# A change to a kernel

A Trainium2 kernel in raw Bass. Each change is traced through the code before it is run; then its result is given, and at the end why.

## The inputs

From the reference program:

~~~python
kernel_name = 'mk_gps_d4_gnn_r16_1f8160'
~~~

The reference program's inputs, by name, type and shape:

~~~text
x: float32 [3125, 256]
src: int32 [50000]
dst: int32 [50000]
edge_weight: float32 [50000]
L0_gnn_W: float32 [256, 256]
L0_gnn_att_src: float32 [4, 64]
L0_gnn_att_dst: float32 [4, 64]
L0_gnn_bias: float32 [256]
L0_gnn_gamma: float32 [256]
L0_gnn_beta: float32 [256]
L0_mix_w_qkv: float32 [256, 768]
L0_mix_b_qkv: float32 [768]
L0_mix_kln_g: float32 [32]
L0_mix_kln_b: float32 [32]
L0_mix_vln_g: float32 [32]
L0_mix_vln_b: float32 [32]
L0_mix_w1: float32 [256, 256]
L0_mix_b1: float32 [256]
L0_mix_w2: float32 [256, 256]
L0_mix_b2: float32 [256]
L0_ffn_gate_w: float32 [256, 8]
L0_ffn_gate_b: float32 [8]
L0_ffn_W1: float32 [8, 256, 512]
L0_ffn_b1: float32 [8, 512]
L0_ffn_W2: float32 [8, 512, 256]
L0_ffn_b2: float32 [8, 256]
L1_gnn_c1_w1: float32 [256, 256]
L1_gnn_c1_b1: float32 [256]
L1_gnn_c1_w2: float32 [256, 256]
L1_gnn_c1_b2: float32 [256]
L1_gnn_c1_g: float32 [256]
L1_gnn_c1_b: float32 [256]
L1_gnn_bn1_g: float32 [256]
L1_gnn_bn1_b: float32 [256]
L1_gnn_c2_w1: float32 [256, 256]
L1_gnn_c2_b1: float32 [256]
L1_gnn_c2_w2: float32 [256, 256]
L1_gnn_c2_b2: float32 [256]
L1_gnn_c2_g: float32 [256]
L1_gnn_c2_b: float32 [256]
L1_gnn_bn2_g: float32 [256]
L1_gnn_bn2_b: float32 [256]
L1_mix_W_qkv: float32 [256, 384]
L1_mix_W_out: float32 [128, 256]
L1_mix_b_out: float32 [256]
L1_ffn_Wg: float32 [256, 8]
L1_ffn_bg: float32 [8]
L1_ffn_bias: float32 [8]
L1_ffn_W1: float32 [8, 256, 512]
L1_ffn_b1: float32 [8, 512]
L1_ffn_W2: float32 [8, 512, 256]
L1_ffn_b2: float32 [8, 256]
L2_gnn_W: float32 [256, 256]
L2_gnn_att_src: float32 [8, 32]
L2_gnn_att_dst: float32 [8, 32]
L2_gnn_bias: float32 [256]
L2_gnn_gamma: float32 [256]
L2_gnn_beta: float32 [256]
L2_mix_W_qkv: float32 [256, 768]
L2_mix_b_qkv: float32 [768]
L2_mix_W_out: float32 [256, 256]
L2_mix_b_out: float32 [256]
L2_ffn_attention_mask: float32 [8, 1, 1, 256]
L2_ffn_wr: float32 [256, 1]
L2_ffn_br: float32 [1]
L2_ffn_w1: float32 [256, 1024]
L2_ffn_b1: float32 [1024]
L2_ffn_w2: float32 [1024, 256]
L2_ffn_b2: float32 [256]
L3_gnn_W1: float32 [256, 512]
L3_gnn_b1: float32 [512]
L3_gnn_W2: float32 [512, 512]
L3_gnn_b2: float32 [512]
L3_gnn_W3: float32 [512, 256]
L3_gnn_b3: float32 [256]
L3_mix_wq: float32 [256, 256]
L3_mix_wk: float32 [256, 256]
L3_mix_wv: float32 [256, 256]
L3_mix_wo: float32 [256, 256]
L3_mix_bo: float32 [256]
L3_mix_ln_k_g: float32 [64]
L3_mix_ln_k_b: float32 [64]
L3_mix_ln_v_g: float32 [64]
L3_mix_ln_v_b: float32 [64]
L3_ffn_Wr: float32 [256, 8]
L3_ffn_br: float32 [8]
L3_ffn_ln_g: float32 [8, 256]
L3_ffn_ln_b: float32 [8, 256]
L3_ffn_W1: float32 [8, 256, 1024]
L3_ffn_b1: float32 [8, 1024]
L3_ffn_W2: float32 [8, 1024, 256]
L3_ffn_b2: float32 [8, 256]
~~~

## The kernel

This version passes the check below. Parts that the changes do not touch are left out, as marked.

~~~python
import numpy as np
import concourse.bass as bass
from concourse import mybir
from contextlib import ExitStack
F32 = mybir.dt.float32
BF16 = mybir.dt.bfloat16
U16 = mybir.dt.uint16
I32 = mybir.dt.int32
ALU = mybir.AluOpType
ACT = mybir.ActivationFunctionType
AX = mybir.AxisListType.X
N, D, E = 3125, 256, 50000
P, T = 125, 25
# ... lines 14 to 26 left out
    def put(self, name, *key, by=1):
        v = self.value[name] = self.value.get(name, 0) + by
        assert v < 32000, name
        if key:
            self.steps[key] = (name, v)
        return self.sem(name), by
    def land(self, name, *key):
        return self.put(name, *key, by=16)
    def of(self, *key):
        name, v = self.steps.get(key, ("none", 1))
        return self.sem(name), v
# ... lines 38 to 41 left out
        self.aps, self.where = aps, {}
# ... lines 43 to 47 left out
    def take(self, *key, lo=0, hi=8):
        n = self.n[lo, hi] = self.n.get((lo, hi), 0) + 1
        i = lo + n % (hi - lo)
        before, self.held[i], self.where[key] = self.held[i], key, i
        return self.aps[i], before
    def of(self, *key):
        return self.aps[self.where.get(key, 0)]
# ... lines 55 to 62 left out
def bcast(v, n, k=1):
    s = list(v.shape)
    return v.unsqueeze(k).broadcast_to(s[:k] + [n] + s[k:])
def rows(v, n):
    return v.rearrange("(t p) f -> p t f", p=n)
def program(nc, inp, out):
    ctx = ExitStack()
    book = Book(lambda name: ctx.enter_context(nc.semaphore(name)))
    put, land, of, last = book.put, book.land, book.of, book.last
    arena = ctx.enter_context(nc.sbuf_tensor("arena", [128, WORDS], F32))
    banks = Banks([ctx.enter_context(nc.psum_tensor(f"bank{i}", [128, 512], F32)) for i in range(8)])
    def at(off, *dims, p=P, dt=F32):
        n = int(np.prod(dims))
        words = n if dt in (F32, I32) else (n + 1) // 2
        assert off + words <= WORDS, (off, words)
        v = arena[0:p, off:off + words]
        if dt != F32:
            v = v.bitcast(dt)
            v = v[:, 0:n]
        if len(dims) == 2:
            v = v.rearrange("p (a b) -> p a b", a=dims[0])
        elif len(dims) == 3:
            v = v.rearrange("p (a b c) -> p a b c", a=dims[0], b=dims[1])
        return v
    def dd(name, shape, dt=F32):
        return nc.dram_tensor(name, shape, dt, kind="Internal").ap()
# ... lines 89 to 102 left out
    X = at(X0, T, D)
    XN = at(XN0, T, D)
    XT = at(S0, 2, N, p=128)
    ident = at(K0, 128, p=128)
    ones = at(K0 + 128, 128, p=128)
# ... lines 108 to 110 left out
    tri = at(K0 + 520, 125)
# ... lines 112 to 328 left out
        for ps, before in pair:
# ... lines 330 to 559 left out
    def l3_mix_act(e):
# ... lines 561 to 580 left out
        for ci, (n0, w) in enumerate(CH):
# ... lines 582 to 587 left out
            for k in range(2):
# ... lines 589 to 591 left out
                e.activation(m3rc[ci % 2][:, k, 0:w], banks.of(g, "r", ci, k)[:, 0:w], ACT.Copy).then_inc(
# ... lines 593 to 601 left out
    def l3_mix_dve(e):
        g = "m3"
        def spread(u):
# ... lines 605 to 607 left out
            e.tensor_reduce(s2, tv, AX, ALU.add).then_inc(*put("heads_v", g, "summed", u))
# ... lines 609 to 648 left out
    def l1_mix_pe(e):
# ... lines 650 to 663 left out
        for t in range(T):
# ... lines 665 to 670 left out
            e.transpose(ps[0:P, 0:128], m1kT[:, t * P:(t + 1) * P], ident[:, :]).then_inc(*put("mix_p", g + "k", "mm", t))
        yield 220
        ps, before = banks.take(g, "ctx", **HIGH)
# ... lines 674 to 706 left out
    def l1_mix_act(e):
        g = "m1"
        for ci, (n0, w) in enumerate(CH):
            e.wait_ge(*of(g, "kmm", ci))
            e.activation(m1kT[:, n0:n0 + w], banks.of(g, "kT", ci)[:, 0:w], ACT.Copy).then_inc(
                *put("mix_s", g, "kT", ci))
        e.wait_ge(*of("c1a", "table"))
        for t in range(T):
            e.wait_ge(*of(g + "v", "mm", t))
            e.activation(m1vN[:, t, :], banks.of(g + "v", "out", t)[0:P, 0:128], ACT.Copy).then_inc(
                *put("mix_s", g + "v", "out", t))
            if t == 8:
                e.wait_ge(*of(g, "max"))
                e.activation(m1kT, m1kT, ACT.Exp, bias=m1sm[:, 0:1], accum_out=m1sm[:, 1:2]).then_inc(
                    *put("mix_s", g, "exp"))
        for t in range(T):
            e.wait_ge(*of(g + "k", "mm", t))
            e.activation(m1kN[:, t, :], banks.of(g + "k", "out", t)[0:P, 0:128], ACT.Copy).then_inc(
                *put("mix_s", g + "k", "out", t))
        for ci, (n0, w) in enumerate(CH):
# ... lines 727 to 730 left out
            e.activation(m1qc[i][:, 0:w], banks.of(g, "q", ci)[:, 0:w], ACT.Copy).then_inc(*put("mix_s", g, "q", ci))
# ... lines 732 to 734 left out
            e.activation(m1oc[i][:, 0:w], banks.of(g, "o", ci)[:, 0:w], ACT.Copy).then_inc(*put("mix_s", g, "o", ci))
    def l1_mix_dve(e):
        g = "m1"
        for ci, (n0, w) in enumerate(CH):
            yield 8 * ci + 4
            e.wait_ge(*of(g, "kT", ci))
            e.tensor_reduce(m1sm[:, 4 + ci:5 + ci], m1kT[:, n0:n0 + w], AX, ALU.max).then_inc(*put("mix_v"))
        yield 60
        e.wait_ge(*last("mix_v"))
        e.tensor_reduce(m1sm[:, 0:1], m1sm[:, 4:4 + len(CH)], AX, ALU.max, negate=True).then_inc(*put("mix_v", g, "max"))
# ... lines 745 to 784 left out
    def l2_mix_sp(e):
        e.dma_start(m2W, mat(inp["L2_mix_W_qkv"])).then_inc(*land("mix_w"))
        e.dma_start(m2b, inp["L2_mix_b_qkv"][0:512].partition_broadcast(P)).then_inc(*land("mix_w"))
        e.dma_start(m2bv, inp["L2_mix_b_qkv"][512:768].partition_broadcast(128)).then_inc(*land("mix_w"))
# ... lines 789 to 791 left out
    def l2_mix_pe(e):
        g, acc = "m2", {}
        def keys(b):
# ... lines 795 to 801 left out
            for j in range(5):
# ... lines 803 to 812 left out
                e.matmul(acc[2][0:1, 0:D], ones[0:P, 0:1], m2sq[t % 5], start=(t == 0), stop=(t == T - 1)).then_inc(
# ... lines 814 to 867 left out
    def l2_mix_act(e):
        g = "m2"
        def keys(b):
            ts = range(5 * b, 5 * b + 5)
            for t in ts:
# ... lines 873 to 876 left out
                e.activation(m2v[:, t % 10, 0:D], banks.of(g + "v", "out", t)[0:P, 0:D], ACT.Copy).then_inc(
# ... lines 878 to 897 left out
        def queries(ci):
# ... lines 899 to 909 left out
            for j in range(n):
                yield c_q(ci) + 28 + j
                e.wait_ge(*last("mix_s"))
                e.activation(m2junk, q[j], ACT.Square, accum_out=ss[:, j:j + 1]).then_inc(*put("mix_s", g, "qsum", ci))
# ... lines 914 to 916 left out
            for j in range(n):
                yield c_q(ci) + 39 + j
                e.wait_ge(*of(g, "qscale", ci))
                e.activation(q[j], q[j], ACT.Copy, scale=sc[:, j:j + 1]).then_inc(*put("mix_s", g, "qn", n0 // P + j))
            for kk in range(2):
# ... lines 922 to 925 left out
                e.activation(m2qT[ci % 2][:, kk, 0:w], banks.of(g, "turned", ci, kk)[:, 0:w], ACT.Copy).then_inc(
# ... lines 927 to 935 left out
    def l2_mix_dve(e):
        g = "m2"
        def begin():
            yield 0
            e.memset(m2v[:, :, D], 1.0).then_inc(*put("mix_v", g, "ones"))
# ... lines 941 to 1038 left out
    def settle(e, ins, sem, *key):
        ins.then_inc(*put(sem, *key))
        e.wait_ge(*last(sem))
# ... lines 1042 to 1090 left out
    def moe_sp(e, m):
        g = m.g
        def begin():
            for t0 in range(0, T, 5):
                e.dma_start(rows(SUM[0:N, :], P)[:, t0:t0 + 5, :], X[:, t0:t0 + 5, :]).then_inc(*land("moe_z", g, "empty"))
        if m.affine:
            begin()
        for t0 in range(0, T, 5):
# ... lines 1099 to 1101 left out
            e.dma_start(rows(XNT[0:N, :], P)[:, t0:t0 + 5, :], XN[:, t0:t0 + 5, :]).then_inc(*land("moe_t", g, "table"))
# ... lines 1103 to 1119 left out
        for i, t0 in enumerate(range(0, T, 5)):
# ... lines 1121 to 1124 left out
            else:
                e.dma_start(X[:, t0:t0 + 5, :], rows(SUM[0:N, :], P)[:, t0:t0 + 5, :]).then_inc(
# ... lines 1127 to 1129 left out
    def moe_pool(e, m):
# ... lines 1131 to 1141 left out
        e.wait_ge(*of(g, "rows"))
# ... lines 1143 to 1154 left out
    def moe_pe(e, m):
        g = m.g
        e.wait_ge(*of(g, "picked"))
        for key, lhs in (("R", upper), ("TO", ones[0:P, 0:P])):
# ... lines 1159 to 1163 left out
        ps, before = banks.take(g, "rows_")
# ... lines 1165 to 1244 left out
    def moe_dve(e, m):
# ... lines 1246 to 1248 left out
        ps = banks.of(g, "logits")[0:P, 0:200].rearrange("p (t e) -> p t e", e=8)
# ... lines 1250 to 1284 left out
        for i in range(1, 8):
            settle(e, e.tensor_tensor(m.st[:, i:i + 1], m.st[:, i - 1:i], m.tl[:, i - 1:i], ALU.add), "moe_v")
        for i in range(1, 8):
            settle(e, e.scalar_tensor_tensor(out=m.ei, in0=kj, scalar=m.st[:, i:i + 1], in1=m.ei, op0=ALU.is_ge,
# ... lines 1289 to 1291 left out
        settle(e, e.scalar_tensor_tensor(out=m.R, in0=bcast(m.st, T), scalar=float(SLOTS), in1=m.R, op0=ALU.mult,
                                         op1=ALU.add), "moe_v")
        for i, pick in enumerate((m.sel, m.o1)):
            for v, dst in ((m.R, m.sl), (m.cw, m.wi)):
                settle(e, e.tensor_tensor(m.TM, pick, v, ALU.mult), "moe_v")
                settle(e, e.tensor_reduce(dst[:, i, :], m.TM, AX, ALU.add), "moe_v")
        settle(e, e.tensor_scalar(m.shi, m.sl, 1.0 / 128, -127.0 / 256, ALU.mult, ALU.add), "moe_v")
        settle(e, e.tensor_scalar(m.shi, m.shi, MAGIC, None, ALU.add), "moe_v")
        settle(e, e.tensor_scalar(m.shi, m.shi, MAGIC, None, ALU.subtract), "moe_v")
        settle(e, e.scalar_tensor_tensor(out=m.slo, in0=m.shi, scalar=-128.0, in1=m.sl, op0=ALU.mult, op1=ALU.add), "moe_v")
        shi, slo, wi = (v.rearrange("p i t -> p (i t)") for v in (m.shi, m.slo, m.wi))
        e.wait_ge(*of(g, "table"))
        e.tensor_tensor(m.lo1, bcast(iota128[0:P, :], 2 * T), bcast(slo, 128, 2), ALU.is_equal).then_inc(*put("moe_v"))
        e.tensor_tensor(m.hi1, bcast(iota128[0:P, 0:64], 2 * T), bcast(shi, 64, 2), ALU.is_equal).then_inc(*put("moe_v"))
# ... lines 1306 to 1312 left out
        for i in range(2):
            e.wait_ge(*last("moe_v"))
            settle(e, e.tensor_tensor(m.wrest, m.wrest if i else m.wi, m.wb[i], ALU.subtract), "moe_v")
            e.tensor_copy(m.wb[i + 1], m.wrest).then_inc(*put("moe_v"))
        ps = banks.of(g, "rows_")
        e.wait_ge(*of(g, "partmm", 1))
        e.tensor_scalar(m.rno, ps[:, 0:64], 1.0, None, ALU.subtract).then_inc(*put("moe_v"))
        e.wait_ge(*last("moe_v"))
        settle(e, e.scalar_tensor_tensor(out=m.rid, in0=ps[:, 64:128], scalar=float(P), in1=m.rno, op0=ALU.mult, op1=ALU.add),
               "moe_v")
# ... lines 1323 to 1325 left out
        settle(e, e.tensor_scalar(m.rid[:, 0:NT], second, float(N), 128.0, ALU.is_ge, ALU.mult), "moe_v")
        settle(e, e.tensor_tensor(second, second, m.rid[:, 0:NT], ALU.add), "moe_v")
        settle(e, e.tensor_copy(m.ridi, m.rno), "moe_v", g, "rows")
# ... lines 1329 to 1383 left out
    def l2_ffn_sp(e):
# ... lines 1385 to 1387 left out
        e.dma_start(f2row, row_of(0, 0, N).partition_broadcast(P)).then_inc(*land("row", "f2", "row"))
    def l2_ffn_pe(e):
        g = "f2"
        e.wait_ge(*of(g, "loads"))
        ps, before = banks.take(g, "wT")
# ... lines 1393 to 1395 left out
        e.transpose(ps[0:T, 0:P], f2wN, ident[0:P, 0:P]).then_inc(*put("half_p", g, "wTmm"))
# ... lines 1397 to 1426 left out
    def l2_ffn_dve(e):
# ... lines 1428 to 1437 left out
        for ci, (n0, w) in enumerate(CH):
            t0, t1 = n0 // P, (n0 + w) // P
            for t in range(t0, t1):
                sc, lo, hi = f2wN[:, t:t + 1], t * P, (t + 1) * P
                e.wait_ge(*last("half_v"))
                if t:
                    e.tensor_scalar(f2jk[:, 0:lo], f2row[:, 0:lo], sc, None, ALU.is_ge, ALU.add,
                                    accum_out=f2r[:, 0, t:t + 1]).then_inc(*put("half_v"))
                e.wait_ge(*last("half_v"))
                e.tensor_scalar(f2jk[:, lo:N], f2row[:, lo:N], sc, None, ALU.is_gt, ALU.add,
                                accum_out=f2r[:, 1, t:t + 1]).then_inc(*put("half_v"))
                e.wait_ge(*last("half_v"))
                e.scalar_tensor_tensor(out=f2jk[:, lo:hi], in0=f2row[:, lo:hi], scalar=sc, in1=tri, op0=ALU.is_equal,
                                       op1=ALU.mult, accum_out=f2r[:, 2, t:t + 1]).then_inc(*put("half_v"))
# ... lines 1452 to 1463 left out
                                       op1=ALU.add).then_inc(*put("half_v", g, "x", "done", t))
    KC = 416
    NB, PB = 400, 40
    ROWS = KC // 4
    eidx, edl, ew = at(Q0, KC, p=128, dt=I32), at(Q0 + 416, KC, p=128), at(Q0 + 832, KC, p=128)
    etid, etidi = at(Q0 + 1248, KC, p=128), at(Q0 + 1664, KC, p=128, dt=I32)
    efirst = at(Q0 + 2080, KC, p=128)
    sRf, sRb = at(Q0 + 2496, 512, p=ROWS), at(Q0 + 3008, 512, p=ROWS)
    sB = [at(Q0 + 3520 + ROWS * i, ROWS, p=8) for i in range(4)]
    ncnt, nempty, ndinv = at(Q0 + 3936, T), at(Q0 + 3961, T), at(Q0 + 3986, T)
    J128 = at(Q0 + 4011, 128, p=128)
    eTK = at(Q0 + 4139, KC, p=T, dt=BF16)
    iotaL, iotaP = at(Q0 + 4347, P, p=128), at(Q0 + 4472, 1, p=128)
    J104 = J128[0:ROWS, 128 - ROWS:128]
    VAL = at(42000, NB, 6, p=128)
    ADR = at(44400, NB, p=128, dt=I32)
    p0 = XN0
    pSI, pDI = at(p0, NB, dt=I32), at(p0 + 400, NB, dt=I32)
    pT, pL, pW = at(p0 + 800, NB), at(p0 + 1200, NB), at(p0 + 1600, NB)
    pSLOT, pC1 = at(p0 + 2500, NB), at(p0 + 2900, NB)
    pSLOT_K = at(p0 + 2500, KC, p=128)
# ... lines 1485 to 1503 stand in the diff
        e.iota(iotaL.bitcast(I32), pattern=[[1, P]], base=0, channel_multiplier=0).then_inc(*put("prep_g"))
        e.iota(iotaP.bitcast(I32), pattern=[[1, 1]], base=0, channel_multiplier=1).then_inc(*put("prep_g"))
        e.iota(ADR, pattern=[[SPARE, NB]], base=128 * KC - P, channel_multiplier=1).then_inc(*put("prep_g"))
        e.iota(etidi, pattern=[[1, KC]], base=0, channel_multiplier=0).then_inc(*put("prep_g", "p", "iotas"))
        e.memset(J128, 0.0).then_inc(*put("prep_g"))
# ... lines 1509 to 1521 stand in the diff
                e.wait_ge(*of("p", "moved", b - 8))
            e.indirect_dma_start(out=REC[:, :], out_offset=bass.IndirectOffsetOnAxis(ap=ADR[:, b:b + 1], axis=0),
                                 in_=VAL[:, b, :], in_offset=None).then_inc(*land("sort%d" % (b % 8), "p", "moved", b))
        for i in range(8):
            e.wait_ge(*of("p", "moved", NB - 1 - i))
    def edges_sp(e):
        e.dma_start(pDI, inp["dst"].rearrange("(p b) -> p b", b=NB)).then_inc(*land("edges", "p", "targets"))
        e.dma_start(pSI, inp["src"].rearrange("(p b) -> p b", b=NB)).then_inc(*land("edges"))
        e.dma_start(pW, inp["edge_weight"].rearrange("(p b) -> p b", b=NB)).then_inc(
            *land("edges", "p", "edges"))
        e.dma_start(X, rows(inp["x"], P)).then_inc(*land("x", "x"))
    def prep_sp(e):
# ... lines 1534 to 1559 stand in the diff
                e.wait_ge(*of("p", "lifts"))
            for q in range(4):
# ... lines 1562 to 1587 stand in the diff
                               start=True, stop=True)
            ins.then_inc(*put("prep_p", "p", "pairsmm", n))
    def prep_act(e):
        for i in range(3):
# ... lines 1592 to 1636 stand in the diff
        for c, src in ((5, pDI), (2, pW), (0, pSI)):
# ... lines 1638 to 1654 stand in the diff
                e.wait_ge(*of("p", "histmm", c - 2))
            elif c == 0:
# ... lines 1657 to 1664 stand in the diff
        settle(e, e.tensor_scalar(pNCH, banks.of("p", "tot")[:, 0:T], 1.0 / 128, 127.0 / 256, ALU.mult, ALU.add), "prep_v",
               "p", "tot")
        settle(e, e.tensor_scalar(pNCH, pNCH, MAGIC, None, ALU.add), "prep_v")
        settle(e, e.tensor_scalar(pNCH, pNCH, MAGIC, None, ALU.subtract), "prep_v")
        settle(e, e.tensor_tensor_scan(pCS, ones[:, 0:T], pNCH, 0.0, ALU.mult, ALU.add), "prep_v")
        e.wait_ge(*of("p", "upmm"))
        settle(e, e.tensor_copy(pUP[0:P, :], banks.of("p", "up")[0:P, 0:T]), "prep_v", "p", "up")
# ... lines 1672 to 1728 stand in the diff
        settle(e, e.tensor_scalar(etid, pSLOT_K, pCS[:, 0:1], None, ALU.is_ge), "prep_v")
        for t in range(1, T - 1):
            settle(e, e.scalar_tensor_tensor(out=etid, in0=pSLOT_K, scalar=pCS[:, t:t + 1], in1=etid, op0=ALU.is_ge,
                                             op1=ALU.add), "prep_v")
        settle(e, e.tensor_scalar(eTK, etid[0:T, :], iotaP[0:T, :], None, ALU.is_equal), "prep_v", "p", "tiles")
    r0 = XN0
    rREC = at(r0, KC, 6, p=128)
    rDST, rPREV, rNEXT = (at(r0 + 2496 + 512 * i, 512, p=ROWS) for i in range(3))
    rROW = [at(r0 + 4032 + 256 * i, 512, p=ROWS, dt=BF16) for i in range(3)]
    rNEb = at(r0 + 4800, KC, p=128)
    rB = [at(r0 + 5216 + 8 * i, 8, p=ROWS) for i in range(4)]
    rEDGE = at(r0 + 5256, 2, p=1)
    def order_sp(e):
        e.dma_start(rREC.rearrange("p k c -> p (k c)"), REC[0:128 * KC, :].rearrange("(p k) c -> p (k c)", p=128)).then_inc(
            *land("order", "o", "rec"))
        e.wait_ge(*of("o", "edge"))
        e.dma_start(DSTR[:, 0:1], rEDGE[:, 0:1]).then_inc(*land("order_e"))
        e.dma_start(DSTR[:, 512 * ROWS + 1:512 * ROWS + 2], rEDGE[:, 1:2]).then_inc(*land("order_e"))
        e.wait_ge(*of("o", "row", 3))
        e.dma_start(DSTR[:, 1:512 * ROWS + 1].rearrange("o (r j) -> (o r) j", j=512), rDST).then_inc(
            *land("order_e", "o", "dst"))
# ... lines 1750 to 1753 left out
        for i, dst in enumerate((SLR, STR, DLR)):
            e.wait_ge(*of("o", "row", i))
            e.dma_start(dst, rROW[i]).then_inc(*land("order_r", "o", "rows"))
        e.wait_ge(*of("o", "rows"))
        e.wait_ge(*of("o", "near"))
    def order_pe(e):
        e.wait_ge(*of("o", "rec"))
        v = rREC.rearrange("p (r g) c -> p g r c", g=4)
        for i, c in enumerate((3, 4, 1, 5)):
# ... lines 1763 to 1765 left out
            for g in range(4):
                ins = e.transpose(ps[0:ROWS, g * 128:(g + 1) * 128], v[:, g, :, c], ident[:, :])
            ins.then_inc(*put("order_p", "o", "rowmm", i))
        for i, (key, src) in enumerate((("first", rPREV), ("neb", rNEXT))):
            ps, before = banks.take("o", key)
            if before:
                e.wait_ge(*of(*before))
            e.wait_ge(*of("o", key + "row"))
            for g in range(4):
                ins = e.transpose(ps[:, g * ROWS:(g + 1) * ROWS], src[:, g * 128:(g + 1) * 128], ident[0:ROWS, 0:ROWS])
            ins.then_inc(*put("order_p", "o", key + "mm"))
        ps, before = banks.take("o", "rb")
# ... lines 1778 to 1785 left out
        ps, before = banks.take("o", "ends2")
        if before:
            e.wait_ge(*of(*before))
        for i in range(4):
            ins = e.matmul(ps[0:8, i * ROWS:(i + 1) * ROWS], rB[i], ident[0:ROWS, 0:ROWS] if i < 2 else J104, start=True,
                           stop=True)
        ins.then_inc(*put("order_p", "o", "endsmm"))
    def order_act(e):
        for i in range(3):
            e.wait_ge(*of("o", "rowmm", i))
            e.activation(rROW[i], banks.of("o", "row", i)[0:ROWS, :], ACT.Copy).then_inc(*put("order_s", "o", "row", i))
    def order_dve(e):
# ... lines 1798 to 1803 left out
        e.wait_ge(*of("o", "rowmm", 3))
# ... lines 1805 to 1811 left out
        for key, dst in (("first", efirst), ("neb", rNEb)):
            e.wait_ge(*of("o", key + "mm"))
            e.tensor_copy(dst.rearrange("p (r g) -> p g r", g=4), banks.of("o", key)[:, 0:KC].rearrange(
                "p (g r) -> p g r", g=4)).then_inc(*put("order_v", "o", key))
        e.wait_ge(*of("o", "rbmm"))
        settle(e, e.tensor_scalar(sRb, banks.of("o", "rb")[0:ROWS, :], -BIG, None, ALU.mult), "order_v", "o", "rb")
        for i, src in enumerate((sRf, sRb)):
            e.tensor_copy(rB[2 * i], src[:, 0:1].broadcast_to([ROWS, 8])).then_inc(*put("order_v"))
            settle(e, e.tensor_reduce(rB[2 * i + 1][:, 0:1], src, AX, ALU.min), "order_v")
            settle(e, e.tensor_copy(rB[2 * i + 1][:, 1:8], rB[2 * i + 1][:, 0:1].broadcast_to([ROWS, 7])), "order_v", "o",
# ... lines 1822 to 1830 left out
    class Pass:
        def __init__(self, g, table, width, acc, ring, weight=None, factor=None, extra=None):
            self.g, self.table, self.width, self.acc0 = g, table, width, acc
            self.weight, self.factor, self.extra = weight, factor, extra
            self.heads = 0 if factor is None else factor.shape[2]
# ... lines 1836 to 1843 left out
    def pass_pool(e, m, ready=None):
        if ready:
            e.wait_ge(*of(*ready))
        for k in range(KC):
            if k >= RING:
                e.wait_ge(*of(m.g, "summed", k - RING))
            e.indirect_dma_start(out=m.G[k % RING][:, 0:m.width], out_offset=None, in_=m.table[:, :],
                                 in_offset=bass.IndirectOffsetOnAxis(ap=eidx[:, k:k + 1], axis=0)).then_inc(
                *land("pass_g%d" % (k % RING), m.g, "rows", k))
    def pass_pe(e, m, steps=None, room=None):
        upto = beside(steps)
        for k in range(KC):
# ... lines 1856 to 1859 left out
            e.wait_ge(*of(m.g, "onehot", k))
# ... lines 1861 to 1863 left out
            else:
                e.wait_ge(*of(m.g, "rows", k))
# ... lines 1866 to 1868 left out
    def pass_act(e, m, steps=None):
        upto = beside(steps)
        for k in range(KC):
# ... lines 1872 to 1874 left out
            e.activation(m.G[k % RING][:, m.width:m.full], m.extra[:, k, :], ACT.Copy).then_inc(
                *put("pass_s", m.g, "extra", k))
        upto(9 * KC)
    def pass_dve(e, m, steps=None):
        upto = beside(steps)
        offs = []
        def onehot(k):
            if k < KC:
                if k >= SRING:
                    e.wait_ge(*of(m.g, "summed", k - SRING))
                if m.weight is None:
                    ins = e.tensor_scalar(m.S[k % SRING], iotaL, edl[:, k:k + 1], None, ALU.is_equal)
                else:
                    ins = e.tensor_scalar(m.S[k % SRING], iotaL, edl[:, k:k + 1], m.weight[:, k:k + 1], ALU.is_equal,
                                          ALU.mult)
                ins.then_inc(*put("pass_v", m.g, "onehot", k))
        def weigh(k):
            c = m.width // m.heads
            v = m.G[k % RING][:, 0:m.width].rearrange("p (h c) -> p h c", c=c)
            e.wait_ge(*of(m.g, "rows", k))
            e.tensor_tensor(v, v, bcast(m.factor[:, k, :], c, 2), ALU.mult).then_inc(*put("pass_v", m.g, "weighed", k))
        def add(k):
            if k % 16 == 0:
                offs[:] = [0] * 16 if e is count else nc.values_load_multi_w_load_instructions(
# ... lines 1899 to 1906 left out
        onehot(0)
        onehot(1)
        lag = 2 if m.heads else 1
        for k in range(KC + lag):
            upto(k)
            onehot(k + 2)
# ... lines 1913 to 1918 left out
    class Gat:
        def __init__(self, g, pre, H, C, eps, ng, w0):
            self.g, self.pre, self.H, self.C, self.eps, self.looks = g, pre, H, C, eps, KC // 16 - ng
            self.table, self.terms = dd("TAB" + g, [N, H * (C + 1)]), dd("TERM" + g, [N, H])
# ... lines 1923 to 1965 left out
    def source_loads_sp(e, a):
        e.dma_start(a.W[:, :, 0:D], mat(inp[a.pre + "_W"])).then_inc(*land("gat_w"))
        for v, name in zip(a.att, ("_att_src", "_att_dst")):
            e.dma_start(v, inp[a.pre + name].rearrange("a b -> (a b)").partition_broadcast(128)).then_inc(
                *land("gat_w", a.g, "loads"))
    def source_sp(e, a):
        e.wait_ge(*of(a.g, "ones"))
        for t0 in range(0, T, 5):
            e.wait_ge(*of(a.g, "out", t0 + 4))
            e.wait_ge(*of(a.g, "out", t0 + 3))
            e.dma_start(rows(a.table, P)[:, t0:t0 + 5, :], a.h1[:, t0:t0 + 5].rearrange("p t h c -> p t (h c)")).then_inc(
                *land("gat_t", a.g, "table"))
        e.wait_ge(*of(a.g, "term"))
        e.dma_start(rows(a.terms, P), a.asT).then_inc(*land("gat_u", a.g, "terms"))
# ... lines 1980 to 1982 left out
    def source_act(e, a):
        for t in range(1, T, 2):
            e.wait_ge(*of(a.g, "mm", t))
            ps = banks.of(a.g, "out", t)[0:P, :]
            e.activation(a.h1[:, t, :, 0:a.C], ps[:, 0:D].rearrange("p (h c) -> p h c", c=a.C), ACT.Copy).then_inc(
                *put("gat_s"))
            e.activation(a.asad[:, :, :, t], ps[:, D:D + 2 * a.H].rearrange("p (a h) -> p a h", a=2), ACT.Copy).then_inc(
# ... lines 1990 to 1996 left out
    def source_dve(e, a):
        e.memset(a.h1[:, :, :, a.C], 1.0).then_inc(*put("gat_v", a.g, "ones"))
# ... lines 1999 to 2008 left out
        settle(e, e.scalar_tensor_tensor(out=a.slN, in0=a.slN, scalar=0.2, in1=a.slN, op0=ALU.mult, op1=ALU.max), "gat_v")
# ... lines 2010 to 2017 left out
    def logits_sp(e, a):
        for n, i in enumerate(a.order):
# ... lines 2020 to 2025 left out
            for j, src in enumerate((SLR, DLR, STR)):
                if i >= a.looks and j != 1:
                    continue
                e.dma_start(a.pieces[n % 3][j], src.rearrange("r j -> (r j)")[i * 2048:(i + 1) * 2048].partition_broadcast(
                    (P, P, T)[j])).then_inc(*land("logit_p%d" % (n % 3), a.g, "piece", i))
# ... lines 2031 to 2082 left out
    def spread_act(e, a):
        H = a.H
        for n in range(6 * H):
            if n % 2:
                e.wait_ge(*of(a.g, "adxmm", n))
                e.activation(a.adx[:, n, :], banks.of(a.g, "adx", n)[0:P, 0:KC], ACT.Copy).then_inc(
                    *put("logit_s", a.g, "adx", n))
    def spread_dve(e, a):
# ... lines 2091 to 2097 left out
        for s in range(3):
            e.tensor_copy(a.as3[s], (a.hi, a.mid, a.lo)[s][0].rearrange("p h t -> p (h t)")).then_inc(*put("logit_v"))
# ... lines 2100 to 2110 left out
    def logits_dve(e, a):
        H, HT = a.H, a.H * T
        per = 512 // HT - (1 if H == 4 else 0)
        def hots(n):
            if n < KC // 16:
                i = a.order[n]
                e.wait_ge(*of(a.g, "piece", i))
# ... lines 2118 to 2143 left out
        settle(e, e.scalar_tensor_tensor(out=a.as_, in0=a.as_, scalar=0.2, in1=a.as_, op0=ALU.mult, op1=ALU.max), "logit_v")
        settle(e, e.tensor_tensor(a.ex, a.as_, a.ds_[:, :, H:2 * H], ALU.max), "logit_v", a.g, "logits")
    def largest_pe(e, a):
        H = a.H
        e.wait_ge(*of(a.g, "logits"))
        for h in range(H):
            v = a.ex[:, :, h].rearrange("p (r g) -> p g r", g=4)
            for i in range(2):
# ... lines 2152 to 2159 left out
                ins.then_inc(*put("big_p", a.g, "rowmm", i, h))
        for i in range(2):
# ... lines 2162 to 2165 left out
            e.matmul(ps[0:H, 0:ROWS], a.ends[i], J104 if i else ident[0:ROWS, 0:ROWS], start=True, stop=True).then_inc(
# ... lines 2167 to 2171 left out
            e.transpose(ps[0:ROWS, 0:H], a.endT[2 * i], ident[0:H, 0:H]).then_inc(*put("big_p", a.g, "inmm", i))
# ... lines 2173 to 2195 left out
    def largest_act(e, a):
        for h in range(a.H):
            e.wait_ge(*of(a.g, "rowmm", 1, h))
            e.activation(a.F[1][:, h, :], banks.of(a.g, "row", 1, h)[0:ROWS, :], ACT.Copy).then_inc(
                *put("big_s", a.g, "row", 1, h))
        for h in range(a.H):
            e.wait_ge(*of(a.g, "colmm", 1, h))
            e.activation(a.back[:, h, :], banks.of(a.g, "col", 1, h)[:, 0:KC], ACT.Copy).then_inc(
# ... lines 2204 to 2206 left out
    def largest_dve(e, a):
        H = a.H
        for h in range(H):
            e.wait_ge(*of(a.g, "rowmm", 0, h))
            e.tensor_copy(a.F[0][:, h, :], banks.of(a.g, "row", 0, h)[0:ROWS, :]).then_inc(*put("big_v", a.g, "row", 0, h))
        def scan(i):
            for h in range(H):
                ins = e.tensor_tensor_scan(a.F[i][:, h, :], (sRf, sRb)[i], a.F[i][:, h, :], -BIG, ALU.add, ALU.max)
            return ins
# ... lines 2216 to 2247 left out
        e.tensor_tensor(a.ex, a.as_, a.fm, ALU.subtract).then_inc(*put("big_v", a.g, "less"))
# ... lines 2249 to 2251 left out
    def rows_sp(e, a, free=None):
# ... lines 2253 to 2255 left out
        for t0 in range(0, T, 5):
            e.dma_start(a.h1[:, t0:t0 + 5].rearrange("p t h c -> p t (h c)"), rows(a.table, P)[:, t0:t0 + 5, :]).then_inc(
# ... lines 2258 to 2276 left out
        settle(e, e.scalar_tensor_tensor(out=den, in0=v[:, :, :, C], scalar=a.eps, in1=exs, op0=ALU.add, op1=ALU.add),
               "join_v")
# ... lines 2279 to 2320 left out
    def table_sp(e, g, table, src, done):
        for t0 in range(0, T, 5):
            for t in range(t0, t0 + 5):
                e.wait_ge(*of(*done(t)))
            e.dma_start(rows(table, P)[:, t0:t0 + 5, :], src[:, t0:t0 + 5, :]).then_inc(*land("table", g, "table"))
# ... lines 2326 to 2391 left out
    def conv_act(e, g, bb):
# ... lines 2393 to 2398 left out
        for ci, (n0, w) in enumerate(CH):
# ... lines 2400 to 2402 left out
            e.activation(c1ag[ci % 2][:, 1, 0:w], banks.of(g, "turned", ci, 1)[:, 0:w], ACT.Copy).then_inc(
# ... lines 2404 to 2530 left out
    def scaled_act(e, g, dst, f):
        for t in range(1, T, 2):
            e.wait_ge(*of(g, "mm", t))
            e.activation(dst[:, t, :], banks.of(g, "out", t)[0:P, 0:f], ACT.Copy, scale=ndinv[:, t:t + 1]).then_inc(
# ... lines 2535 to 2582 left out
    def l3_gnn_act(e):
        l3_mix_act(e)
        for ci, (n0, w) in enumerate(CH):
# ... lines 2586 to 2588 left out
            e.activation(d3ag[ci % 2][:, 1, 0:w], banks.of("d3a", "turned", ci, 1)[:, 0:w], ACT.Copy).then_inc(
# ... lines 2590 to 2882 left out
    count = Count()
    for step in (tensor_program, scalar_program, vector_program, gpsimd_program, sync_program):
# ... lines 2885 to 2921 left out
        elif name in _DERIVED:
# ... lines 2923 to 2934 left out
def kernel(**inputs):
# ... lines 2936 to 2939 left out
    aps = {n: nc.dram_tensor(n, a.shape, mybir.dt.from_np(a.dtype), kind="ExternalInput").ap()
# ... lines 2941 to 2945 left out
~~~

## The check

Each version is built for the chip and then run in the instruction-level simulator with its race detector on. The run must end, and the outputs must be finite and agree with the reference within bounds. A version can fail by a data race, a semaphore race, a deadlock, NaN or inf, wrong values, a read of memory that it has not written, or a refusal by the build. The simulator fills memory that was never written with NaN and refuses most reads of bytes that still belong to an earlier tile.

## Change 1, to the kernel above

~~~diff
--- before.py
+++ after.py
@@ -1485,19 +1485,23 @@
     pCS, pNCH, pTOT, pUP, pBASE = (at(p0 + 3600 + 32 * i, T, p=128) for i in range(5))
     pROW = [at(p0 + 4056 + 250 * i, 4, 125, p=100, dt=BF16) for i in range(3)]
     pCT, pNS = at(p0 + 2500, NB), at(p0 + 2900, NB)
-    pSEL = [at(p0 + 4600 + 1000 * i, 20, 2 * T) for i in range(2)]
+    pONES = at(p0 + 4806, 4, 125, p=100, dt=BF16)
+    pHC = [at(p0 + 5060 + 250 * i, 500, dt=BF16) for i in range(2)]
+    pIDB = at(p0 + 5560, P, dt=BF16)
+    pS0 = at(p0 + 5640, T, PB + 1, dt=BF16)
     pST = at(p0 + 6600, NB, T, dt=BF16)
     pX = [at(p0 + 11600 + 3500 * i, PB, 2 * T + P, p=128, dt=BF16) for i in range(2)]
-    pLR = at(p0 + 18600, PB, P, dt=BF16)
-    pHB = at(p0 + 21600, T, NB + 1)
+    pLR = [at(p0 + 18600 + 1250 * i, 20, P, dt=BF16) for i in range(2)]
+    pHB = [at(p0 + 21390 + 1025 * i, T, PB + 1) for i in range(NB // PB)]
     pSL = [at(p0 + 31640 + 1250 * i, 20, P, dt=BF16) for i in range(2)]
     pZ = [at(p0 + 31640 - 31640 * i, PB, P, p=128, dt=BF16) for i in range(2)]
     pPAD = at(p0 + 31640, KC, 6, p=128)
     pRANK = at(41300, NB)
     pJK = [at(41700 + 63 * i, P, dt=BF16) for i in range(4)]
+    pJS = [at(40600 + 25 * i, 2, T, dt=BF16) for i in range(4)]
     SPARE = 128 - P
     REC = dd("REC", [128 * KC + SPARE * NB, 6])
-    LROW, LIFT = dd("LROW", [NB, P], BF16), dd("LIFT", [3, NB, P], BF16)
+    LROW, LIFT = dd("LROW", [NB, P], BF16), dd("LIFT", [5, NB, P], BF16)
     SLR, STR, DLR = (dd(n, [ROWS, 512], BF16) for n in ("SLR", "STR", "DLR"))
     DSTR = dd("DSTR", [1, 512 * ROWS + 2])
     def prep_pool(e):
@@ -1509,13 +1513,13 @@
         e.wait_ge(*last("prep_g"))
         e.affine_select(out=J128, in_=J128, compare_op=ALU.not_equal, fill=1.0, base=-127, pattern=[[1, 128]],
                         channel_multiplier=1).then_inc(*put("prep_g", "p", "J"))
-        e.wait_ge(*of("p", "count"))
-        for z in pZ:
+        e.memset(pONES, 1.0).then_inc(*put("prep_g", "p", "one"))
+        for x in pX:
             e.wait_ge(*last("prep_g"))
-            e.memset(z[96:128], 1.0).then_inc(*put("prep_g", "p", "lifted"))
+            e.memset(x[96:128, :, 0:2 * T], 0.0).then_inc(*put("prep_g", "p", "blank"))
         for b in range(NB):
-            if b % PB == 0:
-                e.wait_ge(*of("p", "address", b // PB))
+            if b % 20 == 0:
+                e.wait_ge(*of("p", "address", b // 20))
                 if b == 0:
                     e.wait_ge(*of("p", "padded"))
             if b > 7:
@@ -1534,26 +1538,34 @@
         e.wait_ge(*of("p", "pad"))
         e.dma_start(REC[0:128 * KC, :].rearrange("(p k) c -> p (k c)", p=128), pPAD.rearrange("p k c -> p (k c)")).then_inc(
             *land("prep_pad", "p", "padded"))
-        for i, dsts in enumerate(((LROW,), (LIFT[1],), (LIFT[0], LIFT[2]))):
+        e.wait_ge(*of("p", "one"))
+        e.dma_start(LIFT[2].rearrange("(q r) c -> r q c", r=100), pONES).then_inc(*land("prep_rows", "p", "rows"))
+        for i, dsts in enumerate(((LROW,), (LIFT[1], LIFT[3]), (LIFT[0], LIFT[4]))):
             e.wait_ge(*of("p", "rowout", i))
             for dst in dsts:
                 e.dma_start(dst.rearrange("(q r) c -> r q c", r=100), pROW[i]).then_inc(*land("prep_rows", "p", "rows"))
         e.wait_ge(*of("p", "rows"))
-        e.wait_ge(*of("p", "lifted"))
-        for i in range(NB // PB):
-            if i:
-                e.wait_ge(*of("p", "onehot", i - 1))
-            if i > 1:
-                e.wait_ge(*of("p", "pairsmm", 20 * i - 21))
-            e.dma_start(pLR, LROW[i * PB:(i + 1) * PB, :].partition_broadcast(P)).then_inc(*land("prep_b"))
-            e.dma_start(pZ[i % 2][P:P + 2], LIFT[0:2, i * PB:(i + 1) * PB, :]).then_inc(*land("prep_b"))
-            e.dma_start(pX[i % 2][P + 1:P + 3, :, 2 * T:], LIFT[1:3, i * PB:(i + 1) * PB, :]).then_inc(
-                *land("prep_b", "p", "piece", i))
+        e.wait_ge(*of("p", "blank"))
+        for j in range(NB // 20):
+            i, r = j // 2, j % 2
+            if j > 1:
+                e.wait_ge(*of("p", "onehot", j - 2))
+            if r == 0:
+                bs = slice(i * PB, (i + 1) * PB)
+                if i == 0:
+                    e.wait_ge(*of("p", "histmm", NB // 20 - 1))
+                elif i > 1:
+                    e.wait_ge(*of("p", "pairsmm", 20 * i - 21))
+                e.dma_start(pZ[i % 2][P:P + 3], LIFT[0:3, bs, :]).then_inc(*land("prep_z%d" % (i % 2)))
+                e.dma_start(pX[i % 2][P:P + 3, :, 2 * T:], LIFT[2:5, bs, :]).then_inc(
+                    *land("prep_z%d" % (i % 2), "p", "lifted", i))
+            e.dma_start(pLR[r], LROW[j * 20:(j + 1) * 20, :].partition_broadcast(P)).then_inc(
+                *land("prep_b%d" % r, "p", "piece", j))
         e.wait_ge(*of("x"))
     def prep_pe(e):
         e.wait_ge(*of("p", "tl"))
         for i, src in enumerate((pL, pCT, pNS)):
-            ps, before = banks.take("p", "rowout", i)
+            ps, before = banks.take("p", "rowout", i, lo=0, hi=7)
             if before:
                 e.wait_ge(*of(*before))
             if i:
@@ -1562,26 +1574,37 @@
                 ins = e.transpose(ps[0:100, q * 125:(q + 1) * 125], src[:, q * 100:(q + 1) * 100], ident[0:P, 0:P])
             ins.then_inc(*put("prep_p", "p", "rowmm", i))
         e.wait_ge(*of("p", "st"))
+        all_, before = banks.take("p", "count", lo=7, hi=8)
+        if before:
+            e.wait_ge(*of(*before))
+        def count(c):
+            e.wait_ge(*of("p", "small", c))
+            e.matmul(all_[0:P, 0:500], pIDB, pHC[c % 2], start=(c == 0), stop=(c == NB // 20 - 1)).then_inc(
+                *put("prep_p", "p", "countmm", c))
         for c in range(NB // 20):
-            ps, before = banks.take("p", "hist", c)
+            ps, before = banks.take("p", "hist", c, lo=0, hi=7)
             if before:
                 e.wait_ge(*of(*before))
             e.wait_ge(*of("p", "sl", c))
             for j in range(20):
                 ins = e.matmul(ps[0:P, j * T:(j + 1) * T], pSL[c % 2][:, j, :], pST[:, c * 20 + j, :], start=True, stop=True)
             ins.then_inc(*put("prep_p", "p", "histmm", c))
+            if c:
+                count(c - 1)
+        count(NB // 20 - 1)
         e.wait_ge(*of("p", "count"))
         for key, lhs in (("tot", ones[0:P, :]), ("up", upper)):
-            ps, before = banks.take("p", key)
+            ps, before = banks.take("p", key, lo=0, hi=7)
             if before:
                 e.wait_ge(*of(*before))
             e.matmul(ps[0:lhs.shape[1], 0:T], lhs, ncnt, start=True, stop=True).then_inc(*put("prep_p", "p", key + "mm"))
         for n in range(NB // 2):
             i, r = n // 20, n % 20
             if r == 0:
+                e.wait_ge(*of("p", "lifted", i))
                 e.wait_ge(*of("p", "lo", i))
             if n > 7:
-                e.wait_ge(*of("p", "picked", n - 8))
+                e.wait_ge(*of("p", "pairs", n - 8))
             for j in range(2):
                 b = 2 * r + j
                 ins = e.matmul(banks.aps[n % 8][0:P, 175 * j:175 * j + 175], pZ[i % 2][:, b, :], pX[i % 2][:, b, :],
@@ -1592,45 +1615,35 @@
             e.wait_ge(*of("p", "rowmm", i))
             e.activation(pROW[i].rearrange("p q c -> p (q c)"), banks.of("p", "rowout", i)[0:100, 0:500], ACT.Copy).then_inc(
                 *put("prep_s", "p", "rowout", i))
+        e.activation(pIDB, ident[0:P, 0:P], ACT.Copy).then_inc(*put("prep_s"))
         for c in range(NB // 20):
             e.wait_ge(*of("p", "histmm", c))
-            if c == 0:
-                e.wait_ge(*of("p", "hb"))
-            e.activation(pHB[:, :, 1 + c * 20:21 + c * 20], banks.of("p", "hist", c)[0:P, 0:500].rearrange(
-                "p (j t) -> p t j", t=T), ACT.Copy).then_inc(*put("prep_s", "p", "hist", c))
+            if c > 1:
+                e.wait_ge(*of("p", "countmm", c - 2))
+            h = banks.of("p", "hist", c)[0:P, 0:500]
+            e.activation(pHC[c % 2], h, ACT.Copy).then_inc(*put("prep_s", "p", "small", c))
+            e.activation(pHB[c // 2][:, :, 1 + c % 2 * 20:21 + c % 2 * 20], h.rearrange("p (j t) -> p t j", t=T), ACT.Copy).then_inc(
+                *put("prep_s", "p", "hist", c))
         e.wait_ge(*of("p", "deg"))
         e.activation(ndinv, ndinv, ACT.Sqrt).then_inc(*put("prep_s", "p", "root"))
-        def high(i):
-            if i < NB // PB:
-                if i > 1:
-                    e.wait_ge(*of("p", "pairsmm", 20 * i - 21))
-                e.activation(pX[i % 2][0:P, :, 0:T], pHB[:, :, i * PB:(i + 1) * PB].rearrange("p t b -> p b t"), ACT.Copy
-                             ).then_inc(*put("prep_s", "p", "hi", i))
-        e.wait_ge(*of("p", "bases"))
-        high(0)
-        for n in range(NB // 2):
-            i, r = n // 20, n % 20
-            if r == 2:
-                high(i + 1)
-            e.wait_ge(*of("p", "pairs", n))
-            if n > 19 and r % 10 == 0:
-                e.wait_ge(*of("p", "chosen", n // 10 - 2))
-            e.activation(pSEL[n // 10 % 2][:, 2 * (n % 10):2 * (n % 10) + 2, :],
-                         banks.aps[n % 8][0:P, 0:350].rearrange("p (j c) -> p j c", c=175)[:, :, 0:2 * T], ACT.Copy
-                         ).then_inc(*put("prep_s", "p", "picked", n))
+        e.wait_ge(*of("p", "blank"))
+        for i in range(NB // PB):
+            e.wait_ge(*of("p", "scan", i))
+            if i > 1:
+                e.wait_ge(*of("p", "pairsmm", 20 * i - 21))
+            e.activation(pX[i % 2][0:P, :, 0:T], pHB[i][:, :, 0:PB].rearrange("p t b -> p b t"), ACT.Copy
+                         ).then_inc(*put("prep_s", "p", "hi", i))
     def prep_dve(e):
         for v in (iotaL, iotaP):
             e.wait_ge(*of("p", "iotas"))
             settle(e, e.tensor_copy(v, v.bitcast(I32)), "prep_v")
         e.tensor_copy(etid, etidi).then_inc(*put("prep_v"))
-        e.memset(pHB[:, :, 0], 0.0).then_inc(*put("prep_v", "p", "hb"))
         e.memset(pPAD, 0.0).then_inc(*put("prep_v"))
         e.memset(VAL, 0.0).then_inc(*put("prep_v"))
         e.memset(pRANK, 0.0).then_inc(*put("prep_v"))
-        for x in pX:
-            e.memset(x[96:128, :, 0:2 * T], 0.0).then_inc(*put("prep_v"))
-            e.memset(x[96:128, :, 2 * T:], 1.0).then_inc(*put("prep_v"))
+        e.memset(pS0, 1.0).then_inc(*put("prep_v"))
         e.wait_ge(*last("prep_v"))
+        e.memset(pS0[:, :, 0], 0.0).then_inc(*put("prep_v"))
         e.memset(pPAD[:, :, 1], -1.0).then_inc(*put("prep_v"))
         e.memset(pPAD[:, :, 5], -1.0).then_inc(*put("prep_v", "p", "pad"))
         e.wait_ge(*of("p", "edges"))
@@ -1638,17 +1651,16 @@
             ins = e.tensor_copy(VAL[0:P, :, c], src)
             ins.then_inc(*put("prep_v"))
         e.wait_ge(*last("prep_v"))
-        for val, t, l in ((VAL[0:P, :, 5], pT, pL), (VAL[0:P, :, 0], VAL[0:P, :, 4], VAL[0:P, :, 3])):
+        def split(val, t, l, key):
             settle(e, e.tensor_scalar(t, val, 0.008, -0.496, ALU.mult, ALU.add), "prep_v")
             settle(e, e.tensor_scalar(t, t, MAGIC, None, ALU.add), "prep_v")
             settle(e, e.tensor_scalar(t, t, MAGIC, None, ALU.subtract), "prep_v")
             settle(e, e.scalar_tensor_tensor(out=l, in0=t, scalar=-125.0, in1=val, op0=ALU.mult, op1=ALU.add), "prep_v",
-                   "p", "tl" if t is pT else "sltl")
-            if t is pT:
-                settle(e, e.tensor_scalar(pCT, pT, -12.0, None, ALU.add), "prep_v")
-                settle(e, e.scalar_tensor_tensor(out=pNS, in0=pCT, scalar=-0.5, in1=pCT, op0=ALU.mult, op1=ALU.mult),
-                       "prep_v", "p", "lifts")
-        e.tensor_copy(VAL[0:P, :, 1], pL).then_inc(*put("prep_v"))
+                   "p", key)
+        split(VAL[0:P, :, 5], pT, pL, "tl")
+        settle(e, e.tensor_scalar(pCT, pT, -12.0, None, ALU.add), "prep_v")
+        settle(e, e.scalar_tensor_tensor(out=pNS, in0=pCT, scalar=-0.5, in1=pCT, op0=ALU.mult, op1=ALU.mult),
+               "prep_v", "p", "lifts")
         e.tensor_tensor(pST, bcast(iotaL[0:P, 0:T], NB), bcast(pT, T, 2), ALU.is_equal).then_inc(*put("prep_v", "p", "st"))
         for c in range(NB // 20):
             if c > 1:
@@ -1657,8 +1669,36 @@
                 e.wait_ge(*of("p", "padded"))
             e.tensor_tensor(pSL[c % 2], bcast(iotaL[0:P, :], 20), bcast(pL[:, c * 20:(c + 1) * 20], P, 2),
                             ALU.is_equal).then_inc(*put("prep_v", "p", "sl", c))
+        split(VAL[0:P, :, 0], VAL[0:P, :, 4], VAL[0:P, :, 3], "sltl")
+        e.tensor_copy(VAL[0:P, :, 1], pL).then_inc(*put("prep_v"))
+        e.wait_ge(*of("p", "rowmm", 2))
+        e.memset(pSLOT, 0.0).then_inc(*put("prep_v"))
+        def onehot(j):
+            i, r = j // 2, j % 2
+            if i < NB // PB:
+                e.wait_ge(*of("p", "piece", j))
+                if i > 1:
+                    e.wait_ge(*of("p", "pairsmm", 20 * i - 21))
+                bs = slice(20 * r, 20 * r + 20)
+                e.tensor_scalar(pX[i % 2][0:P, bs, 2 * T:], pLR[r], iotaP[0:P, :], None, ALU.is_equal).then_inc(*put("prep_v"))
+                e.tensor_scalar(pZ[i % 2][0:P, bs, :], pLR[r], iotaP[0:P, :], None, ALU.is_equal).then_inc(
+                    *put("prep_v", "p", "onehot", j))
+        def scan(i):
+            if i < NB // PB:
+                v = pHB[i].rearrange("p t b -> p (t b)")
+                settle(e, e.tensor_copy(pHB[i][:, :, 0], pHB[i - 1][:, :, PB] if i else pBASE[0:P, :]), "prep_v")
+                settle(e, e.tensor_tensor_scan(v, pS0.rearrange("p t b -> p (t b)"), v, 0.0, ALU.mult, ALU.add), "prep_v",
+                       "p", "scan", i)
+        def low(i):
+            if i < NB // PB:
+                x = pX[i % 2]
+                e.wait_ge(*of("p", "hi", i))
+                e.tensor_tensor(x[0:P, :, T:2 * T], pHB[i][:, :, 0:PB].rearrange("p t b -> p b t"),
+                                x[0:P, :, 0:T], ALU.subtract).then_inc(*put("prep_v", "p", "lo", i))
         e.wait_ge(*of("p", "hist", NB // 20 - 1))
-        settle(e, e.tensor_reduce(ncnt, pHB[:, :, 1:NB + 1], AX, ALU.add), "prep_v", "p", "count")
+        e.wait_ge(*of("p", "countmm", NB // 20 - 1))
+        settle(e, e.tensor_reduce(ncnt, banks.of("p", "count")[0:P, 0:500].rearrange("p (j t) -> p t j", t=T), AX, ALU.add),
+               "prep_v", "p", "count")
         e.tensor_scalar(nempty, ncnt, 0.0, None, ALU.is_equal).then_inc(*put("prep_v"))
         e.tensor_scalar(ndinv, ncnt, 1.0, None, ALU.add).then_inc(*put("prep_v", "p", "deg"))
         e.wait_ge(*of("p", "totmm"))
@@ -1672,57 +1712,40 @@
         settle(e, e.tensor_tensor(pTOT, pCS, pNCH, ALU.subtract), "prep_v")
         settle(e, e.scalar_tensor_tensor(out=pBASE[0:P, :], in0=pTOT[0:P, :], scalar=128.0, in1=pUP[0:P, :], op0=ALU.mult,
                                          op1=ALU.add), "prep_v")
-        for t in range(T):
-            ins = e.tensor_tensor_scan(pHB[:, t, 0:NB], ones[0:P, 0:1].broadcast_to([P, NB]), pHB[:, t, 0:NB],
-                                       pBASE[0:P, t:t + 1], ALU.mult, ALU.add)
-        settle(e, ins, "prep_v", "p", "bases")
-        def onehots(i, step):
-            if i < NB // PB:
-                x = pX[i % 2]
-                if step == 0:
-                    e.wait_ge(*of("p", "piece", i))
-                    if i > 1:
-                        e.wait_ge(*of("p", "pairsmm", 20 * i - 21))
-                    e.tensor_scalar(x[0:P, :, 2 * T:], pLR, iotaP[0:P, :], None, ALU.is_equal).then_inc(*put("prep_v"))
-                elif step == 1:
-                    e.tensor_scalar(pZ[i % 2][0:P], pLR, iotaP[0:P, :], None, ALU.is_equal).then_inc(
-                        *put("prep_v", "p", "onehot", i))
-                else:
-                    e.wait_ge(*of("p", "hi", i))
-                    e.tensor_tensor(x[0:P, :, T:2 * T], pHB[:, :, i * PB:(i + 1) * PB].rearrange("p t b -> p b t"),
-                                    x[0:P, :, 0:T], ALU.subtract).then_inc(*put("prep_v", "p", "lo", i))
-        for step in range(3):
-            onehots(0, step)
+        scan(0)
+        onehot(0)
+        onehot(1)
+        low(0)
         for n in range(NB // 2):
             i, r = n // 20, n % 20
-            if r in (4, 7, 12):
-                onehots(i + 1, (4, 7, 12).index(r))
+            if r == 0:
+                scan(i + 1)
+            elif r in (4, 8):
+                onehot(2 * i + 1 + r // 4)
+            elif r == 12:
+                low(i + 1)
             e.wait_ge(*of("p", "pairsmm", n))
             if n > 1:
                 e.wait_ge(*of("p", "pairs", n - 2))
             for j in range(2):
-                ins = e.scalar_tensor_tensor(out=pJK[2 * (n % 2) + j], in0=banks.aps[n % 8][0:P, 175 * j + 50:175 * j + 175],
-                                             scalar=1.0, in1=tri, op0=ALU.is_ge, op1=ALU.mult,
-                                             accum_out=pRANK[:, 2 * n + j:2 * n + j + 1])
+                b, ps, o = 2 * n + j, banks.aps[n % 8][0:P, :], 175 * j
+                e.scalar_tensor_tensor(out=pJK[2 * (n % 2) + j], in0=ps[:, o + 50:o + 175], scalar=1.0, in1=tri,
+                                       op0=ALU.is_ge, op1=ALU.mult, accum_out=pRANK[:, b:b + 1])
+                ins = e.scalar_tensor_tensor(out=pJS[2 * (n % 2) + j], in0=ps[:, o:o + 50].rearrange("p (s t) -> p s t", t=T),
+                                             scalar=1.0, in1=bcast(pST[:, b, :], 2), op0=ALU.mult, op1=ALU.mult,
+                                             accum_out=pSLOT[:, b:b + 1])
             ins.then_inc(*put("prep_v", "p", "pairs", n))
             if r % 10 == 9:
-                c = n // 10
-                sel = pSEL[c % 2].rearrange("p b (s t) -> p b s t", t=T)
-                e.wait_ge(*of("p", "picked", n))
-                settle(e, e.tensor_tensor(sel, sel, bcast(pST[:, c * 20:(c + 1) * 20, :], 2, 2), ALU.mult), "prep_v")
-                settle(e, e.tensor_reduce(pSLOT[:, c * 20:(c + 1) * 20], pSEL[c % 2], AX, ALU.add), "prep_v",
-                       "p", "chosen", c)
-            if r == 19:
-                bs = slice(i * PB, (i + 1) * PB)
+                bs = slice(n // 10 * 20, n // 10 * 20 + 20)
                 s, c1 = pSLOT[:, bs], pC1[:, bs]
                 e.wait_ge(*last("prep_v"))
-                settle(e, e.tensor_tensor(s, s, pRANK[:, bs], ALU.add), "prep_v", "p", "rank", i)
+                settle(e, e.tensor_tensor(s, s, pRANK[:, bs], ALU.add), "prep_v")
                 settle(e, e.tensor_scalar(c1, s, 1.0 / 128, -127.0 / 256, ALU.mult, ALU.add), "prep_v")
                 settle(e, e.tensor_scalar(c1, c1, MAGIC, None, ALU.add), "prep_v")
                 settle(e, e.tensor_scalar(c1, c1, MAGIC, None, ALU.subtract), "prep_v")
                 settle(e, e.scalar_tensor_tensor(out=s, in0=c1, scalar=-128.0, in1=s, op0=ALU.mult, op1=ALU.add), "prep_v")
                 settle(e, e.scalar_tensor_tensor(out=s, in0=s, scalar=float(KC), in1=c1, op0=ALU.mult, op1=ALU.add), "prep_v")
-                settle(e, e.tensor_copy(ADR[0:P, bs], s), "prep_v", "p", "address", i)
+                settle(e, e.tensor_copy(ADR[0:P, bs], s), "prep_v", "p", "address", n // 10)
         e.wait_ge(*of("p", "root"))
         e.reciprocal(ndinv, ndinv).then_inc(*put("prep_v"))
         settle(e, e.tensor_copy(pSLOT_K, etid), "prep_v")
~~~

### Trace

1. Hunks in order.
 - Layout: `pSEL` goes; `pONES`, `pHC`, `pIDB`, `pS0`, `pJS` arrive; `pLR` becomes 2 halves, `pHB` becomes 10 blocks of [T, 41], and `LIFT` gets 5 planes.
 - `prep_pool`: memsets `pONES` and `pX[96:128, :, 0:50]`; addresses are awaited per 20 columns.
 - `prep_sp`: LIFT DMAs, then 20 pieces on `prep_b0/1` and lifts on `prep_z0/1`.
 - `prep_pe`: takes use banks 0-6, bank 7 accumulates counts, and the pair loop waits `pairs`.
 - `prep_act`: `pIDB`, `pHC`, `pHB[c // 2]`, `hi`; `picked` goes.
 - `prep_dve`: `pS0` memsets, `split`, `onehot`/`scan`/`low`, count from PSUM, fused slot selection, addresses per 20.

2. Layout, words from p0. `pROW` ends at 4056+750=4806. `pONES` is 4806..5056, `pHC` 5060..5560, `pIDB` 5560..5623, `pS0` (1025 bf16) 5640..6153. `pST` is 6600..11600, `pX` 11600..18600, `pLR` 18600..21100, `pHB` 21390+10*1025=31640, then `pSL`/`pZ[0]`/`pPAD`. None of these abut wrongly. `pJS` is absolute, 40600..40700, below `pRANK` at 41300. Whether it touches `pZ[0]` (ends XN0+34140) or constants depends on XN0 and K0, whose lines are left out. With 6400 words for X ahead of XN0 the end would be 40540, but that is only an assumption.

3. Shared bytes. Can `pZ[0]` be written while `pSL` or `pPAD` is live? DVE `onehot(0)` follows the wait on `hist` 19, which follows `histmm` 19, and DVE waited `padded` before `sl` 0. The SP write to partitions 125-127 waits `histmm` 19, which follows `padded` through `sl`. `pZ[1]` covers pSI..pW. Its DMA touches only partitions 125-127, outside those 125-row buffers. `onehot(2)` at n=4 comes after the VAL copies and settles, and `e.wait_ge(*of("p", "rowmm", 2))` covers PE's read of `pL`. That same wait covers `pSLOT` over `pCT`. All closed.

4. Lift algebra. Z rows 125,126,127 are LIFT 0,1,2 = NS, CT, 1. X rows are LIFT 2,3,4 = 1, CT, NS. The sum is NS + CT*CT' + NS' = -(t-t')²/2, plus 1 for equal l. Hence `is_ge 1.0` means equal target. NS reaches at most 72 in halves, exact in bf16. `rows` totals six DMAs (1+1+2+2), and the wait takes the full 96.

5. DMA semaphores. `lifted` i needs both DMAs of one block. The next use of `prep_z(i%2)` at i+2 follows `pairsmm` 20(i+2)-21=20i+19, which PE issued after waiting `lifted` i. `piece` j reuses `prep_b(j%2)` after `onehot` j-2, which followed DVE's wait on `piece` j-2. The Trainium skill warns that two in-flight DMAs on one semaphore can satisfy an intermediate wait; here no intermediate value is awaited. Closed. Three more semaphore names arise against the 256 on the core, of which some are reserved; the total cannot be formed.

6. PE banks. `take` with (0,7): rowouts 1,2,3; hist 0 at n=4 gets bank 4; hist 19 at n=23 gets 2; tot 3; up 4. `count` gets 7+1%1=7. Can a `start` disturb bank 7? The skill says it clears only its own bank, and every printed prep take stays in 0-6 until the pairs. Pair n=7 uses bank 7, but PE waits `lo` 0, which DVE issues after reducing the counts, and after reading tot and up. DVE has also waited `hist` 19, so ACT's reads are over. For n>7, `pairs` n-8 suffices because ACT no longer reads those banks. A later `take` that found bank 7 still held by it would wait key ("p","count"), which DVE does put.

7. Counting. `pHC` holds counts up to 125, exact in bf16. `pIDB` is [125,125] and the moving operand 500 columns. ACT reads `ident` for `pIDB` after `rowmm` 2, so after PE has already used it. PE waits `small` c, a later `prep_s` value, and ScalarE is a strict FIFO, so `pIDB` is complete. Is there a cycle? At c=10 PE does histmm 10, then count(9), which needs `small` 9, which needs histmm 9 and countmm 7: both earlier. The last is count(19) after the loop. The reduce over `(j t) -> t j` gives all 400 columns. `hist` is put on the second ACT read of the bank, so it covers both.

8. Scan. Block i holds hist in slots 1..40. Slot 0 gets `pBASE` or block i-1's slot 40. `pS0` is 1 with 0 at slot 0, so state*0 + base restarts each t, and later slots add. Slots 0..39 are exclusive prefixes and slot 40 carries over. The slot-0 memset follows `wait_ge(*last("prep_v"))`, so it cannot be overtaken. All inputs are finite at the first scan: slot 0 comes from the copy, slots 1-40 from ACT. Correct.

9. Pipeline by hand. i=0: scan(0), onehots 0 and 1, low(0) after `hi` 0. n=0: scan(1); n=4: onehot(2); n=8: onehot(3); n=12: low(1). n=24: onehot(4) needs `piece` 4, for which SP needs `onehot` 2 and `pairsmm` 19, both past. For i=9 all helpers with index 10 or 20 are skipped. ACT `hi` i+1 needs scan i+1 (r=0) and pairsmm 20i-1, so it is ready by r=12. The initial zeros reach PE through `blank` -> ACT -> `hi` -> DVE `lo`. The pool memset shares partitions 96-124 with `hi`, and ACT waits `blank` first. No cycle.

10. Fused selection. in0 is [125,2,25] in PSUM; in1 is `bcast(pST[:, b, :], 2)`, the same shape in SBUF, so there is only one PSUM tensor. Does bf16 `pJS` lose value before accumulation? Each PSUM entry is one bf16 hi or lo value, times 0 or 1, hence exact either way. Addresses stay under 53248, so hi errs at most 128 and lo is an exact integer. `accum_out` is fp32, into `pSLOT` zeroed earlier. `pJS`/`pJK` reuse is covered by `pairs` n-2. At r%10==9, `wait_ge(*last("prep_v"))` precedes the add; columns 20*(n//10)..+20 match b=0..19 for n=0..9 and 380..399 for n=199.

11. Pool's end. `address` b//20 has 20 values, each put once. VAL columns 3, 4, 1 are written before any address on DVE, so the moved `split` is safe. ADR columns being written differ from those being read.

12. No fault follows from the printed lines. The riskiest new access is the count accumulation held in bank 7 and then reused by pair 7, closed by `e.wait_ge(*of("p", "lo", i))`. Residual doubts are the unseen offsets around 40600 and the changed bank rotation later on. A pass is forecast.

Verdict before the run: it passes the check (chance of passing: 82 in 100).

### Result

The version passed the check. It also gave the right result on a Trainium2 chip.

## Why change 1 passed

A near version failed with a data race:

~~~text
RaceCondition: Single-core race (core 0)
WRITE(arena) without proper synchronization with prior op WRITE(arena) which is Pool instruction #38, but this WRITE is only synchronized with Pool instructions through #34.
Prior Instruction I-79238 :  PL Memset wait:S[prep_g]>=7 out=[dt.bfloat16@arena_set+9866400:[[102400, 32], [175, 40], [1, 50]]] mode=Const constant=0  update:S[prep_g]++1
Current Instruction I-26579 : ACT Activation wait:S[prep_v]>=58 out=[dt.bfloat16@arena_set+36000:[[102400, 125], [175, 40], [1, 25]]] in=[dt.float32@arena_set+27790:[[51200, 125], [1, 40], [41, 25]], 0, 1, 0] func=ActivationFunctionType.Copy  update:S[prep_s]++1
~~~

From that version to this one:

~~~diff
--- before.py
+++ after.py
@@ -1627,4 +1627,5 @@
         e.wait_ge(*of("p", "deg"))
         e.activation(ndinv, ndinv, ACT.Sqrt).then_inc(*put("prep_s", "p", "root"))
+        e.wait_ge(*of("p", "blank"))
         for i in range(NB // PB):
             e.wait_ge(*of("p", "scan", i))
~~~

The easiest place to break is the ownership of `pX`. In the new code Pool clears partitions 96 to 127 with `e.memset(x[96:128, :, 0:2 * T], 0.0)`, while ACT writes the high parts into `pX[i % 2][0:P, :, 0:T]`. Both cover partitions 96 to 124, columns 0 to 24 of each block. Before `hi` 0 none of ACT's other waits follows those memsets: `scan` 0 is put by DVE before `onehot(0)` takes the first piece, which SP sends only after its own `blank` wait. From `scan` 1 on the order would hold through that piece. The added `e.wait_ge(*of("p", "blank"))` in `prep_act` does. The key is put once per buffer and keeps the later value, so both clears are covered.

The near version lacks only that line, and its message names the pair. Pool #38 writes at 9866400 = 96 * 102400 + 36000 with 50 columns; the ACT activation writes at 36000 with 25 columns over 125 partitions, synchronized with Pool only through #34. The input at float32 offset 27790 fits `pHB[0]` if `XN0` is 6400, and 36000 bf16 elements then fit `pX[0]`, so this is `hi` 0.

With the wait, the chain `blank`, `hi`, `lo` carries the zeros and both halves to PE. The deciding rule, that overlapping writes from two engines need a semaphore path, comes from the message and from the skill's account of independent engines.

The trace in hindsight. The forecast was right. Step 9 decided it: "The pool memset shares partitions 96-124 with `hi`, and ACT waits `blank` first" is exactly what the near run shows. Step 12 nevertheless ranked bank 7 as the riskiest access; no run shows that one failing.

One slip, in step 9: "all helpers with index 10 or 20 are skipped" is incomplete. At i=9 the calls are `scan(10)`, `onehot(20)`, `onehot(21)` and `low(10)`, and all four are skipped.

Step 2 rested on a left-out offset. The message's addresses fit `XN0` = 6400, so `pZ[0]` ends at 40540, below `pJS` at 40600. The simulator pass shows no race in the later bank rotation, and the chip gave the right result separately.

To carry over. When the clearing of a buffer moves to another engine, check each engine that writes or reads the overlapping partitions and columns for a wait that follows the clear, since a wait held by a different engine covers only what is chained to it.
